# A change to a kernel

A Trainium2 kernel in raw Bass. Each change is traced through the code before it is run; then its result is given, and at the end why.

## The inputs

The reference program's inputs, by name, type and shape:

~~~text
x: float32 [1, 1024, 128]
ctx_768: float32 [1, 6404, 96]
L0_xattn_Wq: float32 [128, 128]
L0_xattn_bq: float32 [128]
L0_xattn_Wk: float32 [96, 128]
L0_xattn_bk: float32 [128]
L0_xattn_Wv: float32 [96, 128]
L0_xattn_bv: float32 [128]
L0_ffn_Wg: float32 [8, 128]
L0_ffn_ln_scale: float32 [8, 128]
L0_ffn_ln_bias: float32 [8, 128]
L0_ffn_W1: float32 [8, 128, 32]
L0_ffn_b1: float32 [8, 32]
L0_ffn_W2: float32 [8, 32, 128]
L0_ffn_b2: float32 [8, 128]
L1_xattn_Wq: float32 [128, 512]
L1_xattn_Wk: float32 [96, 512]
L1_xattn_Wv: float32 [96, 512]
L1_xattn_Wo: float32 [512, 128]
L1_xattn_bo: float32 [128]
L1_ffn_gw: float32 [128, 32]
L1_ffn_gb: float32 [32]
L1_ffn_w1: float32 [32, 128, 64]
L1_ffn_b1: float32 [32, 64]
L1_ffn_w3: float32 [32, 128, 64]
L1_ffn_b3: float32 [32, 64]
L1_ffn_w2: float32 [32, 64, 128]
L1_ffn_b2: float32 [32, 128]
L1_ffn_sw1: float32 [128, 128]
L1_ffn_sb1: float32 [128]
L1_ffn_sw3: float32 [128, 128]
L1_ffn_sb3: float32 [128]
L1_ffn_sw2: float32 [128, 128]
L1_ffn_sb2: float32 [128]
~~~

## The kernel

This version passes the check below. Parts that the changes do not touch are left out, as marked.

~~~python
from contextlib import ExitStack
import concourse.bass as bass
from concourse import mybir
F32 = mybir.dt.float32
F32R = mybir.dt.float32r
BF16 = mybir.dt.bfloat16
U32 = mybir.dt.uint32
ALU = mybir.AluOpType
ACT = mybir.ActivationFunctionType
AX = mybir.AxisListType.X
P = 128
TOK = 1024
TT = TOK // P
HALF = TOK // 2
D = 128
KEYS = 6404
CD = 96
KT = 126
TILES = 51
CH = 3
CHUNKS = TILES // CH
CK = CH * KT
PADDED = TILES * KT
PAD_AT = KEYS - (TILES - 1) * KT
HEADS = 8
HD = 64
E0, H0 = 8, 32
EG0 = P // H0
G0 = E0 // EG0
E1, H1 = 32, 64
G1 = E1 * H1 // P
GROUPS, TOPK, TOPG = 8, 4, 4
EPS = 1e-5
PAD_SCORE = -1e30
PAIR_W = 3 * P + 2
B_S, B_MX, B_KP, B_ACC, B_AUX = 0, 3, 5, 6, 7
UNROLL = 3
TURNS = (CHUNKS - 2) // UNROLL
def build_program(nc, x, ctx_rows, ctx_t, a_wq, a_bq, a_wkt, a_bk, a_wv, a_bv,
                  f0_wgt, f0_scale, f0_bias, f0_w1, f0_b1, f0_w2, f0_b2,
                  c_wq_in, c_wk_in, c_wv_in, c_wo_in, c_bo_in,
                  f1_gw, f1_gb, f1_pairs, f1_b2, f1_sb2,
                  ident_in, iota_in, spread0_in, spread1_in, out_t):
    with ExitStack() as ctx:
        def sb(name, shape, dt=F32):
            return ctx.enter_context(nc.sbuf_tensor(name, shape, dt))
        def sem(name):
            return ctx.enter_context(nc.semaphore(name))
        def sems(name, n):
            return [sem(f"{name}{i}") for i in range(n)]
        v_dram = nc.dram_tensor("v_scratch", [TILES, KT, HEADS * HD], F32, kind="Internal").ap()
        ps = ctx.enter_context(nc.psum_tensor("ps", [P, 8, HALF], F32))
        ident = sb("ident", [P, P])
        neg_ident = sb("neg_ident", [P, P])
        ones = sb("ones", [P, P])
        iota = sb("iota", [P, E1])
# ... lines 57 to 60 left out
        xn2 = sb("xn2", [P, TT, D])
        xn_t = sb("xn_t", [P, TOK])
        stats = sb("stats", [P, TT, 6])
        mean_var = sb("mean_var", [P, TT, 2])
# ... lines 65 to 72 left out
        q_max = sb("q_max", [P, TOK], F32R)
# ... lines 74 to 78 left out
        row_max = sb("row_max", [P, TT])
# ... lines 80 to 94 left out
        wq1 = sb("wq1", [P, P])
# ... lines 96 to 108 left out
        tr_psum, tr_act, tr_dve = sem("tr_psum"), sem("tr_act"), sem("tr_dve")
        max_scored, max_reduced = sems("max_scored", TT), sems("max_reduced", TT)
        slot_keys, attended = sems("slot_keys", CH), sems("attended", CH)
        scored, exped = sems("scored", 2 * CH), sems("exped", 2 * CH)
        max_found, max_row, shifted = sem("max_found"), sem("max_row"), sem("shifted")
# ... lines 114 to 121 left out
        c_rows, c_wq, c_wk, c_vload, c_qproj, c_qhi, c_qlo, c_qcopy, c_kp, c_khi, c_klo = (
            sem(f"c_{n}") for n in ("rows", "wq", "wk", "vload", "qproj", "qhi", "qlo", "qcopy", "kp", "khi", "klo"))
# ... lines 124 to 128 left out
            sem(f"g_{n}") for n in ("step", "logits", "exp", "cw", "cwt", "cwtsb", "spread_ready", "store"))
# ... lines 130 to 156 left out
        def over_ctx(*shape):
            n, at = 1, used[0]
            for m in shape:
                n *= m
            used[0] += n
            flat = ctx_mem[:, at:at + n]
            return flat.rearrange("p (a b) -> p a b", a=shape[0]) if len(shape) == 2 else flat
# ... lines 164 to 176 left out
        def f32(ap):
            return ap.bitcast(F32)
        def halves(ap):
            return ap.rearrange("p (a b) -> p a b", a=2)
        def cols(half):
            return slice(half * HALF, (half + 1) * HALF)
        def flat(ap):
            return ap.rearrange("p a b -> p (a b)")
        def tile_cols(t):
            return slice(t * P, (t + 1) * P)
        @block.sync
        def _(sp):
# ... lines 189 to 228 left out
            sp.wait_ge(c_qproj, 1)
            sp.dma_start(wq1[:, :], c_wq_in[1]).then_inc(c_wq, 16)
            sp.wait_ge(c_kp, CHUNKS)
            sp.dma_start(wk1[:, :], c_wk_in[1]).then_inc(c_wk, 16)
            def load_v(h):
                sp.wait_ge(c_vslot[CH - 1], h * CHUNKS + 1)
                sp.dma_start(v_tiles[:, bass.ds((h + 1) % 2, 1)].rearrange("p b n d -> p (b n) d"),
                             v_dram_v[bass.ds(h + 1, 1)].rearrange("h p n d -> (h p) n d")).then_inc(c_vload, 16)
            with sp.Fori(0, HEADS - 2) as h:
                load_v(h)
                sp.wait_ge(c_qproj, h + 2)
                sp.dma_start(wq1[:, :], c_wq_in[bass.ds(h + 2, 1)].rearrange("a p c -> p (a c)")).then_inc(c_wq, 16)
                sp.wait_ge(c_kp, (h + 2) * CHUNKS)
                sp.dma_start(wk1[:, :], c_wk_in[bass.ds(h + 2, 1)].rearrange("a p c -> p (a c)")).then_inc(c_wk, 16)
# ... lines 243 to 253 left out
            for half in range(2):
                sp.wait_ge(g_fin[half], 1)
                sp.dma_start(out_t[:, cols(half)], x3_t[:, cols(half)]).then_inc(g_store, 16)
            sp.wait_ge(g_store, 32)
        @block.gpsimd
        def _(pool):
# ... lines 260 to 279 left out
            pool.wait_ge(a_qhi, 1)
            pool.tensor_copy(q_shift[0:CD, :], f32(q_max[0:CD, :])).then_inc(a_qcopy, 1)
            pool.wait_ge(a_qcopy, 1)
            pool.tensor_copy(q_pad[0:CD, :], f32(q_max[0:CD, :])).then_inc(a_qcopy, 1)
            pool.wait_ge(a_qcopy, 2)
            pool.wait_ge(slot_keys[CH - 1], CHUNKS)
# ... lines 286 to 293 left out
            pool.wait_ge(c_rows, 4)
            def add(j, width, last_add, both1, first=False):
                pool.wait_ge(exped[2 * j], both1)
                if width == TOK:
                    pool.wait_ge(exped[2 * j + 1], both1)
                pool.wait_ge(c_padd[(j - 1) % CH], last_add)
                other = zero_col[0:KT, :].to_broadcast([KT, TOK]) if first else psum_pool[:, 0:width]
                pool.tensor_tensor(psum_pool[:, 0:width], other, probs[:, j, 0:width], ALU.add).then_inc(c_padd[j], 1)
            def add_chunk(k, h=None):
                k1 = pool.snap(k + 1)
                both1 = pool.snap(k + (CHUNKS + 1))
                if h is not None:
                    pool.wait_ge(c_sums, h)
                add(0, TOK, k, both1, first=h is not None)
                add(1, TOK, k1, both1)
                add(2, HALF, k1, both1)
# ... lines 310 to 321 left out
        def _(act):
            def std_of(n):
                if n == 0:
                    act.wait_ge(consts, 3)
                act.wait_ge(ln_var, n + 1)
                act.activation(std[:, :], mean_var[:, :, 1], ACT.Sqrt, bias=eps_col[:, :]).then_inc(ln_std, 1)
            def turned(n, dst):
                act.wait_ge(tr_psum, 2 * n + 1)
                act.copy(dst[:, 0:HALF], ps[:, 6, :]).then_inc(tr_act, 1)
            for q in range(CH):
                part = slice(q * CHUNKS, (q + 1) * CHUNKS)
# ... lines 333 to 338 left out
            act.wait_ge(in_wv, 16)
            act.copy(wv1_hi[:, :], wv1_f).then_inc(a_wvs, 1)
            act.wait_ge(a_qk, 2)
            act.copy(halves(q_max[0:CD + 1, :]), ps[0:CD + 1, 0:2, :]).then_inc(a_qhi, 1)
            def v_keys(n, j):
                act.copy(kslot[0:CD, j, :, :].rearrange("p a k -> p (a k)"),
                         f32(keys_hl[0:CD, bass.ds(n, 1), :, :]).rearrange("p n a k -> p (n a k)")
                         ).then_inc(a_vkeys[j], 1)
            def v_evac(j, k1, sixteen_k):
                act.wait_ge(a_vproj[j], k1)
                act.wait_ge(a_vout[j], sixteen_k)
                act.copy(v_stage[:, j, :], ps[0:KT, 4 + j, :]).then_inc(a_vevac[j], 1)
            act.wait_ge(a_clo, CH)
            for j in range(CH):
# ... lines 353 to 363 left out
            def exp0(jj, kv, kp):
                act.wait_ge(attended[jj], kp)
                for half in range(2):
                    u = 2 * jj + half
                    act.wait_ge(scored[u], kv)
                    act.activation(probs[:, jj, cols(half)], ps[0:KT, u % 3, :], ACT.Exp,
                                   scale=float(D) ** -0.5).then_inc(exped[u], 1)
            exp0(0, 1, 0)
# ... lines 372 to 378 left out
            act.wait_ge(attended[CH - 1], CHUNKS)
            act.copy(o0[:, 0:HALF], ps[0:CD + 1, 6, :]).then_inc(a_o, 1)
            std_of(1)
            turned(1, xn_t)
            std_of(2)
            turned(2, xn_t)
            act.wait_ge(f_biassb, 1)
            for n in range(2 * G0):
                g, half = n // 2, n % 2
                act.wait_ge(f_hid, n + 1)
                act.activation(hid0[:, g, cols(half)], ps[:, 2 + n, :], ACT.Gelu, bias=hb0[:, g:g + 1]).then_inc(f_gelu, 1)
                if n == 0:
                    act.wait_ge(f_maskt, 1)
                    act.copy(halves(mask_t), ps[0:E0, 0:2, :]).then_inc(f_masktsb, 1)
            std_of(3)
            turned(3, xn_t)
            def q_hi(n):
                act.wait_ge(c_qproj, n + 1)
                act.wait_ge(c_qcopy, 2 * n)
                act.copy(halves(q_max[:, :]), ps[:, 3:5, :]).then_inc(c_qhi, 1)
            def q_moving(n, part):
                slot = act.snap(n % 2) if not isinstance(n, int) else n % 2
                if part == 0:
                    act.wait_ge(c_qhi, n + 1)
                    dst, src = q_shift2[0:HD, bass.ds(slot, 1), :], q_max[0:HD, :]
                else:
                    act.wait_ge(c_qlo, n + 1)
                    dst, src = q_all2[:, bass.ds(slot, 1), :], q_max[:, :]
                act.copy(dst.rearrange("p a t -> p (a t)"), f32(src)).then_inc(c_qcopy, 1)
            def k_hi(g, kn, slots_read):
                act.wait_ge(c_kp, kn)
                if slots_read is not None:
                    act.wait_ge(slot_keys[CH - 1], slots_read)
                act.copy(keys_hl[:, bass.ds(g * CH, CH), 0, :],
                         ps[:, B_KP, 0:CK].rearrange("p (n k) -> p n k", k=KT)).then_inc(c_khi, 1)
            def tile1(parity, at, jj, both1, both, k):
                act.wait_ge(attended[jj], both)
                act.copy(vslot[:, jj, 0:HD],
                         v_head[:, bass.ds(parity, 1), bass.ds(at, HD)].rearrange("p a d -> p (a d)")).then_inc(c_vslot[jj], 1)
                act.wait_ge(c_padd[jj], k)
                if jj == CH - 1:
                    act.wait_ge(c_dadd, k)
                for half in range(2):
                    u = 2 * jj + half
                    act.wait_ge(scored[u], both1)
                    act.activation(probs[:, jj, cols(half)], ps[0:KT, u % 3, :], ACT.Exp,
                                   scale=float(HD) ** -0.5).then_inc(exped[u], 1)
            def step(parity, g, k, nxt, last=False, q_of=None):
                both = act.snap(k + CHUNKS)
                both1 = act.snap(k + (CHUNKS + 1))
                at = act.snap(g * (CH * HD)) if not isinstance(g, int) else g * CH * HD
                if nxt:
                    k_hi(g, both1, both1)
                tile1(parity, at + HD, 1, both1, both, k)
                if q_of is not None:
                    q_moving(q_of, 0)
                tile1(parity, at + 2 * HD, 2, both1, both, k)
                if q_of is not None:
                    q_moving(q_of, 1)
                if not last:
                    tile1(parity, at + 3 * HD, 0, act.snap(k + (CHUNKS + 2)), both1, act.snap(k + 1))
            def acc_out(h):
                act.wait_ge(attended[CH - 1], (h + 1) * CHUNKS)
                act.wait_ge(c_out, 2 * h - 2)
                act.copy(acc_raw[:, :], ps[:, B_ACC, :]).then_inc(c_acc, 1)
            def head(h, prev, nxt):
                if nxt:
                    q_hi(h + 1)
                if prev:
                    acc_out(h)
                act.wait_ge(c_vload, 16 * h + 16)
                parity = act.snap(h % 2)
                k0 = act.snap(h * CHUNKS)
                tile1(parity, 0, 0, act.snap(k0 + (CHUNKS + 1)), act.snap(k0 + CHUNKS), k0)
                step(parity, 0, k0, nxt, q_of=h + 1 if nxt else None)
                with act.Fori(0, TURNS) as n:
                    for u in range(UNROLL):
                        g = act.snap(n * UNROLL + (u + 1))
                        step(parity, g, act.snap(k0 + g), nxt)
                step(parity, CHUNKS - 1, act.snap(k0 + (CHUNKS - 1)), nxt, last=True)
            q_hi(0)
            with act.Fori(0, CHUNKS) as g:
                k_hi(g, act.snap(g + 1), None)
            q_moving(0, 0)
            q_moving(0, 1)
            head(0, False, True)
            with act.Fori(1, HEADS - 1) as h:
                head(h, True, True)
            head(HEADS - 1, True, False)
            acc_out(HEADS)
            std_of(4)
# ... lines 470 to 473 left out
            act.wait_ge(g_cwt, 1)
            act.copy(halves(cw_t), ps[0:E1, 1:3, :]).then_inc(g_cwtsb, 1)
            def act_item(s, half, i1, i0):
                act.wait_ge(g_u[half], i1)
                act.wait_ge(g_h[half], i0)
                act.activation(silu[:, half, :], ps[:, half, :], ACT.Silu,
                               bias=pair_w[:, s, 3 * P:3 * P + 1]).then_inc(g_silu[half], 1)
# ... lines 481 to 491 left out
        def _(dve):
# ... lines 493 to 507 left out
            def turned(n, dst):
                dve.wait_ge(tr_psum, 2 * n + 2)
                dve.tensor_copy(dst[:, HALF:TOK], ps[:, 7, :]).then_inc(tr_dve, 1)
            dve.wait_ge(in_x, 32)
            dve.tensor_scalar(neg_ident[:, :], ident[:, :], -1.0, None, ALU.mult).then_inc(neg_ready, 1)
            layernorm(0, x_tok, xn)
            turned(0, xn_t)
            dve.wait_ge(in_a, 16 * 6)
            dve.wait_ge(a_q, 2)
            dve.tensor_scalar(halves(q0_t), ps[:, 3:5, :], bq0[:, :], None, ALU.add).then_inc(a_qsb, 1)
            for q in range(CH):
                part = slice(q * CHUNKS, (q + 1) * CHUNKS)
# ... lines 520 to 528 left out
            with dve.Fori(0, CHUNKS) as g:
                k1 = dve.snap(g + 1)
                for i in range(TT):
                    dve.wait_ge(max_scored[i], k1)
                    dve.tensor_reduce(chunk_max[:, i, bass.ds(g, 1)], ps[:, i % 4, 0:CK], AX,
                                      ALU.max).then_inc(max_reduced[i], 1)
            dve.wait_ge(max_reduced[TT - 1], CHUNKS)
            dve.tensor_reduce(row_max[:, :], chunk_max[:, :, :], AX, ALU.max).then_inc(max_found, 1)
            def fill0(n, j):
                dve.tensor_copy(kslot[0:CD + 1, j, :, :].rearrange("p a k -> p (a k)"),
                                f32(keys_hl[0:CD + 1, bass.ds(n, 1), :, :]).rearrange("p n a k -> p (n a k)")
                                ).then_inc(slot_keys[j], 1)
# ... lines 541 to 544 left out
            dve.wait_ge(tr_act, 1)
            dve.wait_ge(tr_dve, 1)
            dve.wait_ge(a_vevac[CH - 1], CHUNKS)
            dve.memset(ps[:, 6:8, :], 0.0).then_inc(a_acczero, 1)
            dve.wait_ge(max_row, 1)
            dve.tensor_tensor(halves(q_shift[CD:CD + 1, :]), ps[CD:CD + 1, 3:5, :], halves(f32(q_max[CD:CD + 1, :])),
                              ALU.add).then_inc(shifted, 1)
# ... lines 552 to 561 left out
            dve.tensor_tensor(w1s.rearrange("p (e j) -> p e j", e=E0), w1_e,
                              sc0.unsqueeze(2).to_broadcast([P, E0, H0]), ALU.mult).then_inc(f_w, 1)
            dve.tensor_tensor(w1b.rearrange("p (e j) -> p e j", e=E0), w1_e,
                              bi0.unsqueeze(2).to_broadcast([P, E0, H0]), ALU.mult).then_inc(f_w, 1)
            dve.wait_ge(a_out, 1)
            out_tiles = ps[:, 0:4, :].rearrange("p b (u c) -> p b u c", u=2)
# ... lines 568 to 583 left out
            dve.tensor_copy(lg0, ps[:, 4, 0:TT * E0]).then_inc(f_step, 1)
            turned(2, xn_t)
            dve.wait_ge(f_step, 1)
            for t in range(TT):
# ... lines 588 to 596 left out
            for t in range(TT):
                ins = dve.tensor_scalar(mask0[:, t, :], iota[:, 0:E0], idxf8[:, t, 0:1], None, ALU.is_equal)
            ins.then_inc(f_mask, 1)
            for n in range(2 * G0):
                g, half = n // 2, n % 2
                dve.wait_ge(f_gelu, n + 1)
                dve.wait_ge(f_spread, n + 1)
                dve.tensor_tensor(hid0[:, g, cols(half)], ps[:, (6 + n) % 8, :], hid0[:, g, cols(half)],
                                  ALU.mult).then_inc(f_masked, 1)
            dve.wait_ge(f_out, 1)
            dve.tensor_tensor(x_tok[:, :, :], ps[:, 2:4, :].rearrange("p b (t d) -> p (b t) d", d=D), x_tok[:, :, :],
                              ALU.add).then_inc(f_x, 1)
            dve.wait_ge(f_x, 1)
            layernorm(3, x_tok, xn)
            turned(3, xn_t)
            dve.wait_ge(in_c, 80)
            def q_lo(n):
                dve.wait_ge(c_qhi, n + 1)
                dve.tensor_tensor(halves(q_max[HD:P, :]), ps[HD:P, 3:5, :], halves(f32(q_max[HD:P, :])),
                                  ALU.subtract).then_inc(c_qlo, 1)
            def k_lo(g, kn):
                dve.wait_ge(c_khi, kn)
                dve.tensor_tensor(keys_hl[0:HD, bass.ds(g * CH, CH), 1, :],
                                  ps[0:HD, B_KP, 0:CK].rearrange("p (n k) -> p n k", k=KT),
                                  f32(keys_hl[0:HD, bass.ds(g * CH, CH), 0, :]), ALU.subtract).then_inc(c_klo, 1)
            def chunk_maxima(i, g, kn, banks):
                dve.wait_ge(max_scored[i], kn)
                dve.tensor_reduce(chunk_max[:, i, bass.ds(g, 1)], ps[:, banks[i % len(banks)], 0:CK], AX,
                                  ALU.max).then_inc(max_reduced[i], 1)
            def fill1(n, j):
                dve.tensor_copy(kslot[:, j, :, :].rearrange("p a k -> p (a k)"),
                                f32(keys_hl[:, bass.ds(n, 1), :, :]).rearrange("p n a k -> p (n a k)")
                                ).then_inc(slot_keys[j], 1)
            def add_output(h, part, banks):
                dve.wait_ge(c_out, 2 * h - 1 + part)
                for t in range(4 * part, 4 * part + 4):
                    ins = dve.scalar_tensor_tensor(out=x_tok[:, t, :], in0=ps[:, banks[part], tile_cols(t % 4)],
                                                   scalar=rden[:, t:t + 1], in1=x_tok[:, t, :],
                                                   op0=ALU.mult, op1=ALU.add)
                ins.then_inc(c_x, 1)
            def reciprocals(h):
                dve.wait_ge(c_sums, h)
                dve.wait_ge(c_x, 2 * h - 2)
                dve.reciprocal(rden[:, :], ps[:, B_AUX, 2 * P:2 * P + TT]).then_inc(c_rden, 1)
                dve.wait_ge(c_rden, h)
            def step(g, k, nxt, fill_at, output_of=None, first=False, banks=(3, 4, 7)):
                both1 = dve.snap(k + (CHUNKS + 1))
                if nxt:
                    both_kn = dve.snap(k + (2 * CHUNKS + 1))
                if fill_at is not None:
                    k2 = dve.snap(k + 2)
                for j in range(CH):
                    if fill_at is not None:
                        dve.wait_ge(scored[2 * j + 1], both1)
                        if j == 0:
                            dve.wait_ge(c_klo, k2)
                            dve.wait_ge(c_khi, k2)
                        fill1(fill_at + j, j)
                    if nxt and j == 0:
                        k_lo(g, both1)
                    if output_of is not None and j == 0:
                        reciprocals(output_of)
                    maxima = ((0, 1), (2, 3, 4), (5, 6, 7))[j]
                    for i in maxima:
                        if output_of is not None and j and i == maxima[-1]:
                            add_output(output_of, j - 1, (B_AUX, B_AUX))
                        if nxt:
                            chunk_maxima(i, g, both_kn, banks)
                    if j == CH - 1:
                        dve.wait_ge(exped[2 * CH - 1], both1)
                        if first:
                            dve.tensor_copy(psum_dve, probs[:, CH - 1, HALF:TOK]).then_inc(c_dadd, 1)
                        else:
                            dve.wait_ge(c_dadd, k)
                            dve.tensor_tensor(psum_dve, psum_dve, probs[:, CH - 1, HALF:TOK], ALU.add).then_inc(c_dadd, 1)
            def copy_wo(h, prev_index):
                dve.wait_ge(c_out, 2 * h - 2)
                dve.tensor_copy(wo_slot[:, :], wo1[:, bass.ds(prev_index, 1), :].rearrange("p a d -> p (a d)")).then_inc(c_wo, 1)
            def head(h, prev, nxt):
                dve.wait_ge(max_reduced[TT - 1], (h + 2) * CHUNKS)
                dve.tensor_reduce(row_max[:, :], chunk_max[:, :, :], AX, ALU.max).then_inc(max_found, 1)
                if prev:
                    copy_wo(h, h - 1)
                slot = dve.snap(h % 2) if prev else 0
                dve.wait_ge(max_row, h + 2)
                dve.tensor_tensor(q_shift2[HD:HD + TT, bass.ds(slot, 1), :].rearrange("p a (t c) -> p (a t) c", c=P),
                                  ps[HD:HD + TT, B_AUX, 0:P].unsqueeze(1).to_broadcast([TT, TT, P]),
                                  diag[HD:HD + TT, :].unsqueeze(2).to_broadcast([TT, TT, P]), ALU.mult).then_inc(shifted, 1)
                if prev:
                    dve.wait_ge(c_acc, h)
                dve.memset(ps[:, B_ACC, :], 0.0).then_inc(c_acczero, 1)
                if nxt:
                    q_lo(h + 1)
                k0 = dve.snap(h * CHUNKS)
                step(0, k0, nxt, CH, output_of=h if prev else None, first=True, banks=(3, 4))
                with dve.Fori(0, TURNS) as n:
                    for u in range(UNROLL):
                        g = dve.snap(n * UNROLL + (u + 1))
                        step(g, dve.snap(k0 + g), nxt, dve.snap(g * CH + CH))
                step(CHUNKS - 1, dve.snap(k0 + (CHUNKS - 1)), nxt, 0 if nxt else None)
            q_lo(0)
            with dve.Fori(0, CHUNKS) as g:
                k1 = dve.snap(g + 1)
                k_lo(g, k1)
                both1 = dve.snap(g + (CHUNKS + 1))
                for i in range(TT):
                    chunk_maxima(i, g, both1, (0, 1, 2, 7))
            dve.wait_ge(c_rows, 4)
            dve.wait_ge(c_klo, CHUNKS)
            for j in range(CH):
                dve.wait_ge(scored[2 * j + 1], CHUNKS)
                fill1(j, j)
            for j in range(CH):
                dve.wait_ge(a_vout[j], 16 * CHUNKS)
            dve.tensor_tensor(x_tok[:, :, :], x_tok[:, :, :], bo1[:, :].unsqueeze(1).to_broadcast([P, TT, D]),
                              ALU.add).then_inc(c_bo, 1)
            dve.wait_ge(c_bo, 1)
            head(0, False, True)
            with dve.Fori(1, HEADS - 1) as h:
                head(h, True, True)
            head(HEADS - 1, True, False)
            copy_wo(HEADS, HEADS - 1)
            reciprocals(HEADS)
            for part in range(2):
                add_output(HEADS, part, (3, 4))
            dve.wait_ge(c_x, 2 * HEADS)
            layernorm(4, x_tok, xn)
            turned(4, xn_t)
            turned(5, x3_t)
            steps = [0]
            def link(ins):
                steps[0] += 1
                ins.then_inc(g_step, 1)
                dve.wait_ge(g_step, steps[0])
            dve.wait_ge(g_logits, 1)
            logits = ps[:, 0, 0:TT * E1].rearrange("p (t e) -> p t e", e=E1)
            def over(col, *shape):
                return col.unsqueeze(len(shape)).to_broadcast([P, *shape])
            link(dve.tensor_reduce(gm, logits, AX, ALU.max))
            dve.tensor_tensor(gp, logits, over(gm, TT, E1), ALU.subtract).then_inc(g_exp, 1)
# ... lines 737 to 780 left out
            def gated(s, half, i1, i0, shared=False):
                dve.wait_ge(g_silu[half], i1)
                dve.wait_ge(g_y[half], i0)
                ins = dve.scalar_tensor_tensor(out=hgate[:, half, :], in0=ps[:, 2 + half, :],
                                               scalar=pair_w[:, s, 3 * P + 1:3 * P + 2], in1=silu[:, half, :],
                                               op0=ALU.add, op1=ALU.mult)
                ins.then_inc(g_h[half], 1)
                if not shared:
                    dve.wait_ge(g_h[half], i1)
                    dve.wait_ge(g_gate[half], i1)
                    dve.tensor_tensor(hgate[:, half, :], ps[:, 4 + half, :], hgate[:, half, :],
                                      ALU.mult).then_inc(g_hg[half], 1)
# ... lines 793 to 802 left out
            for half in range(2):
                dve.wait_ge(g_y[half], G1 + 1)
                dve.scalar_tensor_tensor(out=x3_t[:, cols(half)], in0=ps[:, 6 + half, :], scalar=sb2[:, :],
                                         in1=x3_t[:, cols(half)], op0=ALU.add, op1=ALU.add).then_inc(g_fin[half], 1)
        @block.tensor
        def _(pe):
            def turn(n, src):
                for t in range(TT):
                    ins = pe.transpose(ps[:, 6 + t // 4, tile_cols(t % 4)], src[:, t, :], ident[:, :])
                    if t % 4 == 3:
                        ins.then_inc(tr_psum, 1)
            def turned(n):
                pe.wait_ge(tr_act, n + 1)
                pe.wait_ge(tr_dve, n + 1)
            pe.wait_ge(in_x, 32)
            pe.wait_ge(ln_out, 1)
# ... lines 819 to 821 left out
            for half in range(2):
                pe.matmul(ps[:, 3 + half, :], wq0[:, :], xn_t[:, cols(half)], start=True, stop=True).then_inc(a_q, 1)
            pe.wait_ge(a_qsb, 1)
            for half in range(2):
                pe.matmul(ps[0:CD + 1, half, :], wkt0[:, :], q0_t[:, cols(half)], start=True, stop=True).then_inc(a_qk, 1)
            pe.wait_ge(a_qhi, 1)
            pe.wait_ge(a_chi, CH)
# ... lines 829 to 831 left out
            with pe.Fori(0, CHUNKS) as g:
                k1 = pe.snap(g + 1)
                for i in range(TT):
                    pe.wait_ge(max_reduced[(i - 4) % TT], k1 if i >= 4 else g)
                    pe.matmul(ps[:, i % 4, 0:CK], q_max[0:CD + 1, tile_cols(i)],
                              keys_hl[0:CD + 1, bass.ds(g * CH, CH), 0, :], start=True, stop=True).then_inc(max_scored[i], 1)
# ... lines 838 to 848 left out
            for t in range(TT):
                ins = pe.matmul(ps[CD:CD + 1, B_MX + t // 4, tile_cols(t % 4)], row_max[:, t:t + 1], neg_ident[:, :],
                                start=True, stop=True)
            ins.then_inc(max_row, 1)
            def scores0(jj, kv, kp):
                pe.wait_ge(slot_keys[jj], kv)
                for half in range(2):
                    u = 2 * jj + half
                    pe.wait_ge(exped[(u + 3) % 6], kv if u >= 3 else kp)
                    s = ps[0:KT, u % 3, :]
                    pe.matmul(s, kslot[0:CD + 1, jj, 0, :], q_shift[0:CD + 1, cols(half)], start=True, stop=False)
                    pe.matmul(s, kslot[0:CD, jj, 0, :], q_all[0:CD, cols(half)], start=False, stop=False)
                    pe.matmul(s, kslot[0:CD + 1, jj, 1, :], q_pad[0:CD + 1, cols(half)], start=False,
                              stop=True).then_inc(scored[u], 1)
            def attend0(j, k1, k16):
                for half in range(2):
                    pe.wait_ge(exped[2 * j + half], k1)
                pe.wait_ge(a_cslot[j], k16)
                for half in range(2):
                    ins = pe.matmul(ps[0:CD + 1, 6 + half, :], vslot[:, j, 0:CD + 1], probs[:, j, cols(half)],
                                    start=False, stop=False, skip_group_check=True)
                ins.then_inc(attended[j], 1)
# ... lines 871 to 898 left out
            for t in range(TT):
                ins = pe.matmul(ps[:, 4, t * E0:(t + 1) * E0], xn_t[:, tile_cols(t)], wgt, start=True, stop=True)
            ins.then_inc(f_logits, 1)
            pe.wait_ge(ln_out, 3)
# ... lines 903 to 907 left out
            for n in range(2 * G0):
                g, half = n // 2, n % 2
                pe.matmul(ps[:, 2 + n, :], w1s[:, tile_cols(g)], xn_t[:, cols(half)], start=True, stop=True).then_inc(f_hid, 1)
            pe.wait_ge(f_mask, 1)
            for t in range(TT):
# ... lines 913 to 915 left out
            for n in range(2 * G0):
                g, half = n // 2, n % 2
                pe.matmul(ps[:, (6 + n) % 8, :], spread0[:, g, :], mask_t[:, cols(half)], start=True, stop=True).then_inc(f_spread, 1)
            pe.wait_ge(f_masked, 2 * G0)
            for t in range(TT):
                o = ps[:, 2 + t // 4, tile_cols(t % 4)]
                for g in range(G0):
                    pe.matmul(o, hid0[:, g, tile_cols(t)], w2_0[:, g, :], start=(g == 0), stop=False)
                ins = pe.matmul(o, mask_t[:, tile_cols(t)], b2_0[:, :], start=False, stop=True)
            ins.then_inc(f_out, 1)
            pe.wait_ge(ln_out, 4)
            turn(3, xn)
            turned(3)
            pe.wait_ge(in_c, 80)
            def q_proj(n):
                for half in range(2):
                    ins = pe.matmul(ps[:, 3 + half, :], wq1[:, :], xn_t[:, cols(half)], start=True, stop=True)
                ins.then_inc(c_qproj, 1)
            def k_proj(g, kb):
                pe.wait_ge(c_klo, kb)
                pe.matmul(ps[:, B_KP, 0:CK], wk1[:, :], ctx_f[:, bass.ds(g * CK, CK)], start=True, stop=True).then_inc(c_kp, 1)
            def max_scores(i, g, kn, both_kn, both_kb, banks):
                if i == 0:
                    pe.wait_ge(c_khi, kn)
                if i >= len(banks):
                    pe.wait_ge(max_reduced[i - len(banks)], both_kn)
                elif both_kb is not None:
                    last = [n for n in range(TT) if n % len(banks) == i][-1]
                    pe.wait_ge(max_reduced[last], both_kb)
                pe.matmul(ps[:, banks[i % len(banks)], 0:CK], q_max[:, tile_cols(i)],
                          keys_hl[:, bass.ds(g * CH, CH), 0, :], start=True, stop=True).then_inc(max_scored[i], 1)
            def scores1(jj, kv, kp, slot):
                pe.wait_ge(slot_keys[jj], kv)
                for half in range(2):
                    u = 2 * jj + half
                    pe.wait_ge(exped[(u + 3) % 6], kv if u >= 3 else kp)
                    s = ps[0:KT, u % 3, :]
                    pe.matmul(s, kslot[:, jj, 0, :], flat(q_all2[:, bass.ds(slot, 1), cols(half)]), start=True, stop=False)
                    pe.matmul(s, kslot[0:CD + 1, jj, 1, :], flat(q_shift2[:, bass.ds(slot, 1), cols(half)]), start=False,
                              stop=True).then_inc(scored[u], 1)
            def attend1(j, k1, both1):
                for half in range(2):
                    pe.wait_ge(exped[2 * j + half], both1)
                pe.wait_ge(c_vslot[j], k1)
                for half in range(2):
                    ins = pe.matmul(ps[half * HD:(half + 1) * HD, B_ACC, :], vslot[:, j, 0:HD],
                                    probs[:, j, cols(half)], start=False, stop=False, skip_group_check=True)
                ins.then_inc(attended[j], 1)
            def sum_rows(h):
                pe.wait_ge(c_total, h)
                for t in range(TT):
                    ins = pe.matmul(ps[:, B_AUX, 2 * P + t:2 * P + t + 1], psum_pool[:, tile_cols(t)], ones[0:KT, 0:1],
                                    start=True, stop=True)
                ins.then_inc(c_sums, 1)
            def project_out(h, part, bank, bias):
                if part == 0:
                    pe.wait_ge(c_acc, h)
                    pe.wait_ge(c_wo, h)
                    pe.wait_ge(c_rden, h)
                elif not bias:
                    pe.wait_ge(c_x, 2 * h - 1)
                rows = slice(part * HD, (part + 1) * HD)
                for u in range(4):
                    ins = pe.matmul(ps[:, bank, tile_cols(u)], acc_raw[rows, tile_cols(u)], wo_slot[rows, :],
                                    start=True, stop=True)
                ins.then_inc(c_out, 1)
            def step(slot, g, k, nxt, last=False, start_of=None, output_of=None, x_added=None, banks=(3, 4, 7), tail=True):
                k1 = pe.snap(k + 1)
                both = pe.snap(k + CHUNKS)
                both1 = pe.snap(k + (CHUNKS + 1))
                if nxt:
                    both_kb = pe.snap(k + 2 * CHUNKS) if len(banks) > 2 else None
                    both_kn = pe.snap(k + (2 * CHUNKS + 1))
                    k_proj(g, both)
                def maxima(*which):
                    for i in which:
                        if nxt:
                            max_scores(i, g, both1, both_kn, both_kb, banks)
                scores1(1, both1, both, slot)
                if output_of is not None:
                    sum_rows(output_of)
                if start_of is not None:
                    pe.wait_ge(c_acczero, start_of + 1)
                    if nxt:
                        pe.wait_ge(c_qlo, start_of + 2)
                attend1(0, k1, both1)
                maxima(0, 1)
                scores1(2, both1, both, slot)
                if x_added is not None and nxt:
                    pe.wait_ge(c_x, x_added)
                maxima(2, 3)
                attend1(1, k1, both1)
                if output_of is not None:
                    project_out(output_of, 0, B_AUX, False)
                maxima(4)
                if not last:
                    scores1(0, pe.snap(k + (CHUNKS + 2)), both1, slot)
                maxima(5, 6)
                if tail:
                    attend1(2, k1, both1)
                if output_of is not None:
                    project_out(output_of, 1, B_AUX, False)
                maxima(7)
            def head(h, prev, nxt):
                if nxt:
                    pe.wait_ge(c_wq, 16 * h + 16)
                    pe.wait_ge(c_wk, 16 * h + 16)
                    for i in (TT - 2, TT - 1):
                        pe.wait_ge(max_reduced[i], (h + 2) * CHUNKS)
                    q_proj(h + 1)
                pe.wait_ge(max_found, h + 2)
                pe.matmul(ps[HD:HD + TT, B_AUX, 0:P], row_max[:, :], neg_ident[:, :], start=True, stop=True).then_inc(max_row, 1)
                k0 = pe.snap(h * CHUNKS)
                slot = 0
                if prev:
                    slot = pe.snap(h % 2)
                    attend1(CH - 1, k0, pe.snap(k0 + CHUNKS))
                both, both1 = pe.snap(k0 + CHUNKS), pe.snap(k0 + (CHUNKS + 1))
                pe.wait_ge(shifted, h + 2)
                pe.wait_ge(c_qcopy, 2 * h + 2)
                scores1(0, both1, both, slot)
                step(slot, 0, k0, nxt, start_of=h, output_of=h if prev else None, banks=(3, 4))
                x_added = pe.snap(2 * h) if prev else None
                with pe.Fori(0, TURNS) as n:
                    for u in range(UNROLL):
                        g = pe.snap(n * UNROLL + (u + 1))
                        step(slot, g, pe.snap(k0 + g), nxt, x_added=x_added)
                step(slot, CHUNKS - 1, pe.snap(k0 + (CHUNKS - 1)), nxt, last=True, tail=not nxt)
            q_proj(0)
            pe.wait_ge(c_qlo, 1)
            k_proj(0, 0)
            def first_maxima(g, k1, both0, both1, last):
                for i in range(TT):
                    max_scores(i, g, k1, both1, both0, (0, 1, 2, 7))
                    if i == 0 and not last:
                        k_proj(g + 1, k1)
            with pe.Fori(0, CHUNKS - 1) as g:
                first_maxima(g, pe.snap(g + 1), pe.snap(g + CHUNKS), pe.snap(g + (CHUNKS + 1)), False)
            first_maxima(CHUNKS - 1, CHUNKS, 2 * CHUNKS - 1, 2 * CHUNKS, True)
            pe.wait_ge(c_rows, 4)
            head(0, False, True)
            with pe.Fori(1, HEADS - 1) as h:
                head(h, True, True)
            head(HEADS - 1, True, False)
            pe.wait_ge(c_x, 2 * HEADS - 2)
            sum_rows(HEADS)
            for part in range(2):
                project_out(HEADS, part, 3 + part, True)
            pe.wait_ge(ln_out, 5)
            turn(4, xn)
# ... lines 1066 to 1068 left out
            for t in range(TT):
                o = ps[:, 0, t * E1:(t + 1) * E1]
                pe.matmul(o, xn_t[:, tile_cols(t)], gw[:, :], start=True, stop=False)
                ins = pe.matmul(o, ones[0:1, :], gb[:, :], start=False, stop=True)
            ins.then_inc(g_logits, 1)
# ... lines 1074 to 1079 left out
            for half in range(2):
                pe.matmul(ps[:, 6 + half, :], b2_1[:, :], cw_t[:, cols(half)], start=True, stop=False, skip_group_check=True)
            pe.wait_ge(g_spread_ready, 1)
            def up(s, half, i, i0, w16, shared=False):
                pe.wait_ge(g_w[s], w16)
                pe.wait_ge(g_h[half], i0)
                xs = xn_t[:, cols(half)]
                pe.matmul(ps[:, half, :], pair_w[:, s, 0:P], xs, start=True, stop=True)
                pe.matmul(ps[:, 2 + half, :], pair_w[:, s, P:2 * P], xs, start=True, stop=True).then_inc(g_u[half], 1)
                if not shared:
                    pe.wait_ge(g_hg[half], i0)
                    pe.matmul(ps[:, 4 + half, :], spread1[:, bass.ds(i, 1), :].rearrange("p a c -> p (a c)"),
                              cw_3[:, cols(half)], start=True, stop=True).then_inc(g_gate[half], 1)
            def down(s, half, i1, shared=False):
                if shared:
                    pe.wait_ge(g_h[half], i1)
                else:
                    pe.wait_ge(g_hg[half], i1)
                pe.matmul(ps[:, 6 + half, :], pair_w[:, s, 2 * P:3 * P], hgate[:, half, :], start=False, stop=shared,
                          skip_group_check=True).then_inc(g_y[half], 1)
            def two_pairs(i, last):
                i0 = pe.snap(2 * i)
                i1 = pe.snap(2 * i + 1)
# ... lines 1103 to 1119 left out
def kernel(**inputs):
# ... lines 1121 to 1145 left out
    arrays = {
# ... lines 1147 to 1166 left out
        "c_bo": np.tile(a["L1_xattn_bo"], (P, 1)),
# ... lines 1168 to 1173 left out
        "iota": np.tile(np.arange(E1, dtype=np.float32), (P, 1)),
# ... lines 1175 to 1179 left out
    args = [nc.dram_tensor(n, v.shape, mybir.dt.from_np(v.dtype), kind="ExternalInput").ap() for n, v in arrays.items()]
    out_t = nc.dram_tensor("out_t", [D, TOK], F32, kind="ExternalOutput").ap()
# ... lines 1182 to 1185 left out
~~~

## The check

Each version is built for the chip and then run in the instruction-level simulator with its race detector on. The run must end, and the outputs must be finite and agree with the reference within bounds. A version can fail by a data race, a semaphore race, a deadlock, NaN or inf, wrong values, a read of memory that it has not written, or a refusal by the build. The simulator fills memory that was never written with NaN and refuses most reads of bytes that still belong to an earlier tile.

## Change 1, to the kernel above

~~~diff
--- before.py
+++ after.py
@@ -34,6 +34,7 @@
 PAD_SCORE = -1e30
 PAIR_W = 3 * P + 2
 B_S, B_MX, B_KP, B_ACC, B_AUX = 0, 3, 5, 6, 7
+Q_BANKS = (B_KP, B_AUX)
 UNROLL = 3
 TURNS = (CHUNKS - 2) // UNROLL
 def build_program(nc, x, ctx_rows, ctx_t, a_wq, a_bq, a_wkt, a_bk, a_wv, a_bv,
@@ -395,7 +396,7 @@
             def q_hi(n):
                 act.wait_ge(c_qproj, n + 1)
                 act.wait_ge(c_qcopy, 2 * n)
-                act.copy(halves(q_max[:, :]), ps[:, 3:5, :]).then_inc(c_qhi, 1)
+                act.copy(halves(q_max[:, :]), ps[:, B_KP:B_AUX + 1:2, :]).then_inc(c_qhi, 1)
             def q_moving(n, part):
                 slot = act.snap(n % 2) if not isinstance(n, int) else n % 2
                 if part == 0:
@@ -427,9 +428,11 @@
                 both = act.snap(k + CHUNKS)
                 both1 = act.snap(k + (CHUNKS + 1))
                 at = act.snap(g * (CH * HD)) if not isinstance(g, int) else g * CH * HD
-                if nxt:
+                if nxt and q_of is None:
                     k_hi(g, both1, both1)
                 tile1(parity, at + HD, 1, both1, both, k)
+                if nxt and q_of is not None:
+                    k_hi(g, both1, both1)
                 if q_of is not None:
                     q_moving(q_of, 0)
                 tile1(parity, at + 2 * HD, 2, both1, both, k)
@@ -612,7 +615,7 @@
             dve.wait_ge(in_c, 80)
             def q_lo(n):
                 dve.wait_ge(c_qhi, n + 1)
-                dve.tensor_tensor(halves(q_max[HD:P, :]), ps[HD:P, 3:5, :], halves(f32(q_max[HD:P, :])),
+                dve.tensor_tensor(halves(q_max[HD:P, :]), ps[HD:P, B_KP:B_AUX + 1:2, :], halves(f32(q_max[HD:P, :])),
                                   ALU.subtract).then_inc(c_qlo, 1)
             def k_lo(g, kn):
                 dve.wait_ge(c_khi, kn)
@@ -639,7 +642,7 @@
                 dve.wait_ge(c_x, 2 * h - 2)
                 dve.reciprocal(rden[:, :], ps[:, B_AUX, 2 * P:2 * P + TT]).then_inc(c_rden, 1)
                 dve.wait_ge(c_rden, h)
-            def step(g, k, nxt, fill_at, output_of=None, first=False, banks=(3, 4, 7)):
+            def step(g, k, nxt, fill_at, output_of=None, first=False, banks=(3, 4, 7), found=None):
                 both1 = dve.snap(k + (CHUNKS + 1))
                 if nxt:
                     both_kn = dve.snap(k + (2 * CHUNKS + 1))
@@ -658,10 +661,12 @@
                         reciprocals(output_of)
                     maxima = ((0, 1), (2, 3, 4), (5, 6, 7))[j]
                     for i in maxima:
-                        if output_of is not None and j and i == maxima[-1]:
-                            add_output(output_of, j - 1, (B_AUX, B_AUX))
                         if nxt:
                             chunk_maxima(i, g, both_kn, banks)
+                    if output_of is not None and j:
+                        add_output(output_of, j - 1, (B_AUX, B_AUX))
+                    if j == CH - 1 and found is not None:
+                        row_maxima(found)
                     if j == CH - 1:
                         dve.wait_ge(exped[2 * CH - 1], both1)
                         if first:
@@ -672,15 +677,18 @@
             def copy_wo(h, prev_index):
                 dve.wait_ge(c_out, 2 * h - 2)
                 dve.tensor_copy(wo_slot[:, :], wo1[:, bass.ds(prev_index, 1), :].rearrange("p a d -> p (a d)")).then_inc(c_wo, 1)
-            def head(h, prev, nxt):
+            def row_maxima(h):
                 dve.wait_ge(max_reduced[TT - 1], (h + 2) * CHUNKS)
                 dve.tensor_reduce(row_max[:, :], chunk_max[:, :, :], AX, ALU.max).then_inc(max_found, 1)
+            def head(h, prev, nxt):
+                if not prev:
+                    row_maxima(0)
                 if prev:
                     copy_wo(h, h - 1)
                 slot = dve.snap(h % 2) if prev else 0
                 dve.wait_ge(max_row, h + 2)
                 dve.tensor_tensor(q_shift2[HD:HD + TT, bass.ds(slot, 1), :].rearrange("p a (t c) -> p (a t) c", c=P),
-                                  ps[HD:HD + TT, B_AUX, 0:P].unsqueeze(1).to_broadcast([TT, TT, P]),
+                                  ps[HD:HD + TT, B_MX, 0:P].unsqueeze(1).to_broadcast([TT, TT, P]),
                                   diag[HD:HD + TT, :].unsqueeze(2).to_broadcast([TT, TT, P]), ALU.mult).then_inc(shifted, 1)
                 if prev:
                     dve.wait_ge(c_acc, h)
@@ -693,7 +701,7 @@
                     for u in range(UNROLL):
                         g = dve.snap(n * UNROLL + (u + 1))
                         step(g, dve.snap(k0 + g), nxt, dve.snap(g * CH + CH))
-                step(CHUNKS - 1, dve.snap(k0 + (CHUNKS - 1)), nxt, 0 if nxt else None)
+                step(CHUNKS - 1, dve.snap(k0 + (CHUNKS - 1)), nxt, 0 if nxt else None, found=h + 1 if nxt else None)
             q_lo(0)
             with dve.Fori(0, CHUNKS) as g:
                 k1 = dve.snap(g + 1)
@@ -929,7 +937,7 @@
             pe.wait_ge(in_c, 80)
             def q_proj(n):
                 for half in range(2):
-                    ins = pe.matmul(ps[:, 3 + half, :], wq1[:, :], xn_t[:, cols(half)], start=True, stop=True)
+                    ins = pe.matmul(ps[:, Q_BANKS[half], :], wq1[:, :], xn_t[:, cols(half)], start=True, stop=True)
                 ins.then_inc(c_qproj, 1)
             def k_proj(g, kb):
                 pe.wait_ge(c_klo, kb)
@@ -986,18 +994,20 @@
                 if nxt:
                     both_kb = pe.snap(k + 2 * CHUNKS) if len(banks) > 2 else None
                     both_kn = pe.snap(k + (2 * CHUNKS + 1))
-                    k_proj(g, both)
+                    if start_of is None:
+                        k_proj(g, both)
                 def maxima(*which):
                     for i in which:
                         if nxt:
                             max_scores(i, g, both1, both_kn, both_kb, banks)
                 scores1(1, both1, both, slot)
-                if output_of is not None:
-                    sum_rows(output_of)
                 if start_of is not None:
                     pe.wait_ge(c_acczero, start_of + 1)
                     if nxt:
                         pe.wait_ge(c_qlo, start_of + 2)
+                        k_proj(g, both)
+                if output_of is not None:
+                    sum_rows(output_of)
                 attend1(0, k1, both1)
                 maxima(0, 1)
                 scores1(2, both1, both, slot)
@@ -1020,11 +1030,11 @@
                 if nxt:
                     pe.wait_ge(c_wq, 16 * h + 16)
                     pe.wait_ge(c_wk, 16 * h + 16)
-                    for i in (TT - 2, TT - 1):
-                        pe.wait_ge(max_reduced[i], (h + 2) * CHUNKS)
+                    pe.wait_ge(max_reduced[5], (h + 2) * CHUNKS)
+                    pe.wait_ge(c_klo, (h + 1) * CHUNKS)
                     q_proj(h + 1)
                 pe.wait_ge(max_found, h + 2)
-                pe.matmul(ps[HD:HD + TT, B_AUX, 0:P], row_max[:, :], neg_ident[:, :], start=True, stop=True).then_inc(max_row, 1)
+                pe.matmul(ps[HD:HD + TT, B_MX, 0:P], row_max[:, :], neg_ident[:, :], start=True, stop=True).then_inc(max_row, 1)
                 k0 = pe.snap(h * CHUNKS)
                 slot = 0
                 if prev:
@@ -1047,7 +1057,7 @@
             def first_maxima(g, k1, both0, both1, last):
                 for i in range(TT):
                     max_scores(i, g, k1, both1, both0, (0, 1, 2, 7))
-                    if i == 0 and not last:
+                    if i == 3 and not last:
                         k_proj(g + 1, k1)
             with pe.Fori(0, CHUNKS - 1) as g:
                 first_maxima(g, pe.snap(g + 1), pe.snap(g + CHUNKS), pe.snap(g + (CHUNKS + 1)), False)
~~~

### Trace

1. The diff, in order.
- `Q_BANKS = (B_KP, B_AUX)`, that is banks 5 and 7.
- ACT `q_hi` reads `ps[:, 5:8:2, :]` instead of banks 3 and 4.
- ACT `step`: `k_hi` moves behind `tile1(…,1,…)` when `q_of` is given.
- DVE `q_lo` reads banks 5 and 7.
- DVE `step`: `add_output` comes after the group's maxima; new `found` calls `row_maxima`.
- DVE `head`: row maxima leave the head's start except for head 0; the shift reads `B_MX` (bank 3).
- PE `q_proj` writes banks 5 and 7.
- PE `step`: in step 0 `k_proj` moves behind the `c_qlo` wait, and `sum_rows` behind that.
- PE `head`: waits on `max_reduced[6]` and `[7]` become `max_reduced[5]` and `c_klo`; the row-max matmul goes to bank 3.
- PE `first_maxima`: `k_proj` is issued after i = 3.

2. Operand shape. `5:8:2` gives banks 5 and 7, shape [128, 2, 512], matching `halves(q_max)`. The bank step is a free-dimension step, and partitions still come from dim 0. ACT and DVE may both read fp32 PSUM. Legal.

3. `q_proj(0)`. Is anything still reading banks 5 and 7? Bank 7 last held `turn(3)`, and `turned(3)` waits for `tr_act` and `tr_dve` at 4. Bank 5 held f_hid for n = 3, read by the Gelu. DVE waits `f_gelu` 4 before its last `f_masked`, which PE waited for. PE then waits `c_qlo` 1 before `k_proj(0, 0)` overwrites bank 5, and `q_lo` itself waited on `c_qhi`. Both readers are closed.

4. `first_maxima`. At g = 0, items 0 to 3 use banks 0, 1, 2, 7; item 3 waits `max_reduced[7] >= 17`, already met from layer 0. Then `k_proj(1, 1)` waits `c_klo >= 1`, and DVE runs `k_lo(0)` before its maxima. At g = 8 it waits `c_klo >= 9`, given by `k_lo(8)` first in DVE's turn. At g = 16 there is none. No cycle arises, and bank 5 is rewritten only after both readers.

5. Head entry, steady heads. Does `max_reduced[5]` cover bank 7? Take h = 3. The preceding steps used banks (3, 4, 7): items 0, 3, 6 in bank 3, items 1, 4, 7 in bank 4, items 2 and 5 in bank 7. The last bank 7 read is item 5, and `max_reduced[5] >= 5 * 17 = 85` is its count after head 2's last chunk. `add_output` reads of bank 7 were ordered by the `x_added` wait in step 1. Bank 5 is covered by `c_klo >= 4 * 17 = 68`. These heads close.

6. Head entry, h = 0. Which banks did the preceding maxima use? `max_scores(i, g, k1, both1, both0, (0, 1, 2, 7))`: item 5 is in bank `banks[5 % 4]` = 1, while items 3 and 7 are in bank 7. At g = 16 PE writes item 7 to bank 7 after waiting `max_reduced[3] >= 34`. DVE then runs `chunk_maxima(7, …)`, reading `ps[:, 7, 0:378]`, and raises `max_reduced[7]` to 34.

7. What holds PE before `q_proj(1)` half 1 writes bank 7? `pe.wait_ge(c_rows, 4)`, `c_wq` 16, `c_wk` 16, `max_reduced[5] >= 34`, `c_klo >= 17`. The `c_wq` load waits `c_qproj` 1; the `c_wk` load waits `c_kp` 17, which comes before the item 7 read. `c_klo` 17 is raised before DVE's maxima of g = 16. `max_reduced[5]` reaches 34 when DVE still has items 6 and 7 to reduce. So none of these follows the item 7 read.

8. Could `c_rows` order it? DVE's printed lines from `turned(3)` to `head(0)` contain no `c_rows` increment; DVE itself waits for it after the maxima. The incrementing lines are not printed. Their name and use suggest setup of rows, and no printed line ties them to `max_reduced[7]`. That remains the only escape.

9. Did the earlier version guard this? Its q banks were 3 and 4, untouched by the first maxima, and its first write to bank 7 in head 0 was the row-max matmul behind `max_found`, which DVE raises after item 7. The new `max_found` wait stands after `q_proj(h + 1)`, too late. Thus PE writes bank 7, all 128 partitions and 512 columns, with a DVE read of the same bank unordered. The Trainium skill's PSUM page says a TensorE write and VectorE read of one bank and quadrant together raise a collision, with no arbitration.

10. Row max in bank 3. `max_found` h + 2 follows all DVE reads of the older maxima. In step 0, item 0 overwrites bank 3 only after PE's `shifted` h + 2 wait. For h = 0, bank 3 was last read by the `f_x` addition, ordered through `ln_out` 4. Counting: layer 0 gives 1, head 0 gives 2, the last step of head h gives h + 3, so head 7's wait for 9 is met by head 6. `row_max` is rewritten only after DVE passed `max_row` h + 2. Closed.

11. Step 0 cycles, h = 1. PE issues `scores1(1)`, then waits `c_acczero` 2 and `c_qlo` 3. DVE gets there through `max_row`, `c_acc` 1 and `c_qhi` 3. ACT's `q_hi(2)` needs only `c_qproj` 3 and `c_qcopy` 4, and `acc_out` needs the attend PE issued before. ACT's `tile1` for slot 1 needs `scored[2]` and `scored[3]`, issued before `k_proj`; `k_hi` then finds `c_kp` 35. `slot_keys[2] >= 35` was met at the end of the previous head. No cycle.

12. `add_output` order, h = 1. DVE reduces items 2, 3, 4, then adds part 0. PE issues `project_out` part 0 before item 4, so item 4 arrives without needing that addition. Part 1 waits `c_x >= 1`, raised before DVE asks for items 5 to 7. Item 7 comes after part 1 on PE, and DVE adds part 1 last. `sum_rows` writes bank 7 after `c_qlo`, hence after both q readers. Closed.

13. Weighing. No deadlock or unwritten read was found. The fault met first is in head 0: `q_proj(1)` writes bank 7 while item 7 of chunk 16 may still be read by DVE, because the wait names item 5, correct only for the three-bank rotation. An unordered pair is what a race detector should report, ahead of any wrong maximum. The forecast is a data race on PSUM bank 7.

Verdict before the run: it fails with a data race (chance of passing: 5 in 100).

### Result

The version failed with a data race.

~~~text
PsumBankConflict: PSUM bank conflict (core 0): PE WRITE(ps) and the earlier DVE READ(ps) both use PSUM bank 7, partitions 0-31, and nothing orders them: the earlier instruction is DVE instruction #499 and engine PE is only synchronized with DVE instructions through #497.
Prior Instruction I-1794 : DVE TensorReduce out=[dt.float32@chunk_max_set:R[DVE_tmp_1799][[136, 128], [1, 1]]] in=[dt.float32@ps_set+3584:[[4096, 128], [1, 378]]] op=AluOpType.max axis=AxisListType.X  update:S[max_reduced7]++1
Current Instruction I-3542 :  PE Matmult out=[dt.float32@ps_set+3584:[[4096, 128], [1, 512]]] in=[dt.float32@xn_t_set+512:[[1024, 128], [1, 512]], dt.float32@wq1_set:[[128, 128], [1, 128]]] start_tensor_calc=True stop_tensor_calc=True tile_size=(128, 128) tile_position=(0, 0)  update:S[c_qproj]++1
~~~

## Trying a fix

Steps 6, 7 and 9 found this fault: the prior instruction, which raises `max_reduced7`, is item 7 in bank 7; the matmul raising `c_qproj` is `q_proj(1)`'s second half. In head 0 PE must wait for `max_reduced[TT - 1]`; later heads keep item 5.

~~~diff
--- before.py
+++ after.py
@@ -1031,5 +1031,5 @@
                     pe.wait_ge(c_wq, 16 * h + 16)
                     pe.wait_ge(c_wk, 16 * h + 16)
-                    pe.wait_ge(max_reduced[5], (h + 2) * CHUNKS)
+                    pe.wait_ge(max_reduced[5 if prev else TT - 1], (h + 2) * CHUNKS)
                     pe.wait_ge(c_klo, (h + 1) * CHUNKS)
                     q_proj(h + 1)
~~~

Head 0 now waits for `max_reduced[7]` at 34, which DVE raises in its loop before the waits that lead to `head(0)`, so no cycle arises. Item 3's read of bank 7 comes earlier on DVE and is covered too. Later heads still wait for item 5, last in bank 7 of the three-bank rotation. The remaining risk is a second fault in the moved `k_proj`, `k_hi` or row maxima; their printed counts close. Chance of passing: 90 in 100.

The patched version passed the check.

The pass confirms that the wait closes the pair and that no second failure was hidden; the patched version was not run on a chip. The patch cures the fault. It gives up overlap in head 0: `q_proj(1)`'s half 0 in bank 5 also waits for item 7. The cause's "must wait" is too strong, since awaiting `max_found` before `q_proj` would order the read too. No other printed place shows the slip.

## Why change 1 failed

The deciding rule is the Trainium skill's on the PSUM page: two engines sharing a bank and quadrant need an order between their accesses. That page says colliding accesses raise an error and mostly corrupt reads. A chip is therefore exposed whenever the two overlap, or when the write comes first; not run. Before the change, `q_proj` used banks 3 and 4 and stood behind waits on items 6 and 7.

The trace in hindsight. The forecast was right, and by the real cause. Steps 6 and 7 decided it.

In step 9, "The new `max_found` wait" is wrong on one word: `pe.wait_ge(max_found, h + 2)` is an unchanged line, already behind `q_proj(h + 1)` before the change.

Step 8 rested on unprinted `c_rows` increments; the message settles it, since nothing orders the pair. The recounts of 85, 68, 35 and 9 in steps 5, 10 and 11 hold. The failing run stopped at head 0 and did not test steps 10 to 12; the patched version, which keeps those lines, passed, in agreement with them.

To carry over. When a PSUM writer moves to another bank, or its wait is narrowed to one item, compute that bank's last reader for each rotation that can precede it, the first head's separately from the steady ones.
